# A change to a kernel

A Trainium2 kernel in raw Bass. Each change is traced through the code before it is run; then its result is given, and at the end why.

## The inputs

The reference program's inputs, by name, type and shape:

~~~text
L0_attn_x: float32 [4, 512, 256]
L0_attn_wq: float32 [256, 256]
L0_attn_wk: float32 [64, 256]
L0_attn_wv: float32 [64, 256]
L0_attn_wo: float32 [256, 256]
L0_ffn_SU_ug: float32 [256]
L0_ffn_SU_dp: float32 [1024]
L0_ffn_Wscale_ug: float32 [2048]
L0_ffn_Wscale_dp: float32 [256]
L0_ffn_W_up: float32 [1024, 256]
L0_ffn_W_gate: float32 [1024, 256]
L0_ffn_W_down: float32 [256, 1024]
L1_attn_weight_qkv: float32 [768, 256]
L1_attn_weight_out: float32 [256, 256]
L1_ffn_gate_weight: float32 [64, 256]
L1_ffn_e_score_correction_bias: float32 [64]
L1_ffn_gate_proj: float32 [64, 176, 256]
L1_ffn_up_proj: float32 [64, 176, 256]
L1_ffn_down_proj: float32 [64, 256, 176]
~~~

## The kernel

This version passes the check below. Parts that the changes do not touch are left out, as marked.

~~~python
import numpy as np
from contextlib import ExitStack
import concourse.bass as bass
from concourse import mybir
F32 = mybir.dt.float32
BF16 = mybir.dt.bfloat16
FP16 = mybir.dt.float16
U32 = mybir.dt.uint32
I32 = mybir.dt.int32
ALU = mybir.AluOpType
ACT = mybir.ActivationFunctionType
AX = mybir.AxisListType
P = 128
B, T, D = 4, 512, 256
TOK = B * T
NT = TOK // P
TPB = T // P
KD = D // P
EPS = 1e-5
H0, HKV, HD = 32, 8, 8
REP = H0 // HKV
QK = H0 * HD + HKV * HD
QKV = QK + HKV * HD
SCALE0 = HD ** -0.5
NP_ = 3
# ... lines 26 to 30 left out
NI0 = INTER0 // P
H1, DH1 = 16, 16
SCALE1 = DH1 ** -0.5
NE, TOPK, NG, TOPG = 64, 8, 8, 4
# ... lines 35 to 41 left out
NLOAD = NBLK + 4
# ... lines 43 to 50 left out
def sbuf(ctx, nc, name, shape, dt=F32):
    return ctx.enter_context(nc.sbuf_tensor(name, shape, dt))
def psum(ctx, nc, name, shape, dt=F32):
    return ctx.enter_context(nc.psum_tensor(name, shape, dt))
def sems(ctx, nc, *names):
    return [ctx.enter_context(nc.semaphore(n)) for n in names]
def prime(eng, *semaphores):
    for s in semaphores:
        eng.sem_inc(s, 1)
def apart(eng, sem):
    eng.sem_inc(sem, 1)
class Chain:
    def __init__(self, eng, sem):
        self.eng, self.sem, self.base, self.n = eng, sem, 0, 0
    def did(self, ins):
        ins.then_inc(self.sem, 1)
        self.n += 1
    def last(self):
        self.eng.wait_ge(self.sem, self.base + self.n)
    def step(self, ins):
        self.did(ins)
        self.last()
    def enter(self, i, per):
        self.start = self.n
        self.base = i * per
    def leave(self, count, per):
        assert self.n - self.start == per, (self.n - self.start, per)
        self.base, self.n = 0, self.start + count * per
def layer0(nc, t, x_sb, yn):
    ctx = ExitStack()
    with ctx:
# ... lines 82 to 91 stand in the diff
        causal = sbuf(ctx, nc, "a_causal", [P, P], BF16)
        mask = sbuf(ctx, nc, "a_mask", [P, T])
        w_qkv = sbuf(ctx, nc, "a_w_qkv", [P, KD, QKV])
# ... lines 95 to 103 stand in the diff
        mv = sbuf(ctx, nc, "a_mv", [P, NT, 2])
        var = sbuf(ctx, nc, "a_var", [P, NT])
        std = sbuf(ctx, nc, "a_std", [P, NT])
        rstd = sbuf(ctx, nc, "a_rstd", [P, NT])
        xnT = sbuf(ctx, nc, "a_xnT", [P, NX, KD, HALF])
        qk = sbuf(ctx, nc, "a_qk", [P, 2, QK])
# ... lines 110 to 117 stand in the diff
        qT = sbuf(ctx, nc, "a_qT", [RQ, NQ, HKV, T], BF16)
        kT = sbuf(ctx, nc, "a_kT", [RQ, 2, HKV, T], BF16)
        masked = sbuf(ctx, nc, "a_masked", [P, 2, T], BF16)
        headmax = sbuf(ctx, nc, "a_headmax", [P, 2, HKV, TPB])
        negmaxT = sbuf(ctx, nc, "a_negmaxT", [HKV * TPB, P])
        m_rest = sbuf(ctx, nc, "a_m_rest", [HKV * TPB, P])
        m_parts = sbuf(ctx, nc, "a_m_parts", [HKV * TPB, 2, NP_, P], BF16)
        probs = sbuf(ctx, nc, "a_probs", [P, HKV, 1280])
        y_raw = sbuf(ctx, nc, "a_y_raw", [P, T])
        rden = sbuf(ctx, nc, "a_rden", [P, TPB, 4])
        spare = probs[:, :, :].rearrange("p g c -> p (g c)")
        w_raw = spare[:, 0:4096].rearrange("p (k m i) -> p k m i", k=KD, m=2)
        wd_raw = spare[:, 4096:6144].rearrange("p (j d) -> p j d", d=D)
# ... lines 131 to 136 stand in the diff
        ps_t = psum(ctx, nc, "a_ps_t", [P, TPB, P])
        ps_f = psum(ctx, nc, "a_ps_f", [P, 512])
        ps_r = psum(ctx, nc, "a_ps_r", [P, 512])
        ps_parts = ps_r[:, :].bitcast(BF16).rearrange("p (m c) -> p m c", c=P)
        ps_h = (ps_f[:, :], ps_t[:, :, :].rearrange("p a c -> p (a c)"))
        (id_in, const_in, mask_in, ones_in, had_in, wgu_in, wd_in, wqkv_in, scale_in, dve_step, pool_step,
         had_ready, had_copied, down_had, down_copied, w_ready, v_clear, var_ready, std_ready, rstd_ready,
# ... lines 144 to 157 stand in the diff
        k_loaded = sems(ctx, nc, "a_k_loaded0", "a_k_loaded1")
        block = ctx.enter_context(nc.Block())
        UNITS = [[(0, 0)], [(3, 0), (1, P)], [(2, 0)]]
# ... lines 161 to 168 stand in the diff
        def parts_at(s):
            f = (s - 2) // 8 + EARLY - 1
            return f if s % 8 == 2 and f < NT else None
# ... lines 172 to 184 stand in the diff
            def store(f):
# ... lines 186 to 214 stand in the diff
                    sp.dma_start(qT[MROW + p:MROW + p + 1, n % NQ].rearrange("p g s -> p (g s)"),
# ... lines 216 to 222 stand in the diff
                if n:
                    load_maximum(n - 1)
                if n + TPB < NT:
# ... lines 226 to 238 stand in the diff
            q3 = qk[:, f % 2, :].rearrange("p (h c) -> p h c", c=HD)
            q4 = qk[:, f % 2, :].rearrange("p (h c r) -> p h c r", c=HD // 2, r=2)
            b4 = rot_b[:, :].rearrange("p (h c r) -> p h c r", c=HD // 2, r=2)
            cos = rope[:, f % TPB, 0:1, :].to_broadcast([P, QK // HD, HD])
            sin = rope[:, f % TPB, 1:2, :].rearrange("p a (c r) -> p a c r", r=2)
            ch.did(E.tensor_tensor(rot[:, :].rearrange("p (h c) -> p h c", c=HD), q3, cos, ALU.mult))
            for r in range(2):
                ch.did(E.tensor_tensor(b4[:, :, :, r], q4[:, :, :, 1 - r],
                                       sin[:, :, :, r].to_broadcast([P, QK // HD, HD // 2]), ALU.mult))
            ch.last()
# ... lines 249 to 297 stand in the diff
                    pool.wait_ge(m_in, (n - 1) * NP_ * 16)
                mp = m_parts[:, n % 2]
                nc.gpsimd.tensor_copy(mp[:, 0, :], negmaxT[:, :]).then_inc(m_split, 1)
                pool.wait_ge(m_split, n * NP_ + 1)
                nc.gpsimd.tensor_tensor(m_rest[:, :], negmaxT[:, :], mp[:, 0, :], ALU.subtract)\
                  .then_inc(m_rested, 1)
                pool.wait_ge(m_rested, n + 1)
                nc.gpsimd.tensor_copy(mp[:, 1, :], m_rest[:, :]).then_inc(m_split, 1)
                pool.wait_ge(m_split, n * NP_ + 2)
# ... lines 307 to 314 stand in the diff
                    split(n - 1)
                if f + 1 < NT:
                    normalize_x(nc.gpsimd, f + 1, xn_pool)
                if f < NT:
# ... lines 319 to 343 stand in the diff
                if n >= NX:
                    act.wait_ge(gu_ready, (n - NX + 1) * NI0)
                ps = ps_s[:, f % 2, 0:D] if f < EARLY else ps_r[:, 0:D]
                nc.scalar.activation(xnT[:, n % NX, :, f % 2 * P:(f % 2 + 1) * P],
                                     ps.rearrange("p (k c) -> p k c", k=KD), ACT.Copy).then_inc(xT_copied, 1)
            def copy_qkv(f):
                act.wait_ge(qkv_ready, f + 1)
                if f >= 2:
                    act.wait_ge(*rotated(f - 2))
                if f // TPB >= NV:
                    act.wait_ge(pv_done, (f // TPB - NV + 1) * 8)
                ps = ps_e[:, f % 2, :] if f < EARLY else ps_r[:, :]
                nc.scalar.activation(qk[:, f % 2, :], ps[:, 0:QK], ACT.Copy).then_inc(qkv_copied, 1)
                nc.scalar.activation(v_pad[:, f % (NV * TPB), :, 0:HD],
                                     ps[:, QK:QKV].rearrange("p (g d) -> p g d", d=HD),
                                     ACT.Copy).then_inc(qkv_copied, 1)
            def copy_parts(f):
                act.wait_ge(partsT_ready, f + 1)
# ... lines 362 to 384 stand in the diff
                nc.scalar.activation(w_gu[:, m, w, h * 512:(h + 1) * 512], ps_h[c % 2], ACT.Copy,
# ... lines 386 to 391 stand in the diff
                act.wait_ge(gu_ready, n * NI0 + i + 1)
                if n * NI0 + i >= 2:
                    act.wait_ge(h_ready, n * NI0 + i - 1)
                nc.scalar.activation(th[:, i % 2, :], ps_f[:, 0:HALF], ACT.Tanh,
                                     scale=half_g[:, i:i + 1]).then_inc(th_ready, 1)
            act.wait_ge(half_ready, 1)
            for s in range(END):
# ... lines 399 to 402 left out
                if y is not None:
                    act.wait_ge(pv_done, y + 1)
                    if y:
                        act.wait_ge(yT_ready, y)
                    nc.scalar.activation(y_raw[:, :], ps_y[:, :], ACT.Copy).then_inc(y_copied, 1)
                i = s - LAG
                if 0 <= i < HEADS:
# ... lines 410 to 416 stand in the diff
                        nc.scalar.activation(probs[:, i % HKV, UCOL[u]:UCOL[u + 1]],
                                             ps_e[:, (i * 3 + u) % 2, 0:w],
                                             ACT.Exp, scale=SCALE0).then_inc(exp_done, 1)
                f = front_at(s, 1)
# ... lines 421 to 429 left out
        def _(dve):
            V = nc.vector
            ch = Chain(dve, dve_step)
            def statistics(b0, b1):
                for f in range(b0 * TPB, b1 * TPB):
                    if f % TPB == 0:
                        dve.wait_ge(x_in[f // TPB], 16)
                    ch.did(V.bn_stats(stats[:, f, :], x_sb[:, f, :]))
                ch.last()
                for f in range(b0 * TPB, b1 * TPB):
                    ch.did(V.bn_aggr(mv[:, f, :], stats[:, f, :]))
                ch.last()
                s = slice(b0 * TPB, b1 * TPB)
                V.tensor_scalar(var[:, s], mv[:, s, 1], EPS, None, ALU.add).then_inc(var_ready, 1)
            def invert(b0, b1, n):
                s = slice(b0 * TPB, b1 * TPB)
# ... lines 446 to 468 stand in the diff
                if n >= 2:
                    dve.wait_ge(max_done, n - 1)
                for q, c in MUNITS[u]:
                    w = (q + 1) * P
# ... lines 473 to 476 left out
            def normalize(y):
                dve.wait_ge(yT_ready, y + 1)
                y4 = ps_t[:, :, :].rearrange("p a (j c) -> p a j c", c=VW)
                V.reciprocal(rden[:, :, :], y4[:, :, :, HD]).then_inc(den_ready, 1)
                dve.wait_ge(den_ready, y + 1)
# ... lines 482 to 484 left out
                V.tensor_tensor(o[:, :, G, :, h, :], y4[:, :, :, 0:HD],
                                rden[:, :, :].rearrange("p a (j c) -> p a j c", c=1)
                                .to_broadcast([P, TPB, 4, HD]), ALU.mult).then_inc(norm_done, 1)
            def gate(n, i):
                dve.wait_ge(th_ready, n * NI0 + i + 1)
                V.scalar_tensor_tensor(th[:, i % 2, :], th[:, i % 2, :], 1.0, ps_f[:, 0:HALF],
                                       ALU.add, ALU.mult).then_inc(g_ready, 1)
                if n and i == 0:
                    dve.wait_ge(down_ready, n * 2)
                dve.wait_ge(g_ready, n * NI0 + i + 1)
                V.scalar_tensor_tensor(hT[:, i, :], ps_f[:, HALF:2 * HALF], half_gu[:, i:i + 1],
                                       th[:, i % 2, :], ALU.mult, ALU.mult).then_inc(h_ready, 1)
            def add(n, i):
                f = n * 2 + i
                dve.wait_ge(down_ready, f + 1)
                V.tensor_tensor(x_sb[:, f, :], x_sb[:, f, :], ps_f[:, 0:D], ALU.add).then_inc(added, 1)
            for s in range(END):
# ... lines 502 to 504 left out
                if s % HKV == 1 and s > HKV and s // HKV <= STEPS:
                    n = s // HKV - 1
                    dve.wait_ge(mT_ready, n + 1)
                    if n:
                        dve.wait_ge(m_split, n * NP_)
# ... lines 510 to 514 left out
                if n is not None:
                    if c < NI0:
                        gate(n, c)
                    elif c % 2:
                        add(n, (c - NI0) // 2)
# ... lines 520 to 534 stand in the diff
                ps = ps_s[:, f % 2, :] if f < EARLY else ps_r[:, :]
                for k in range(KD):
                    ins = nc.tensor.transpose(ps[:, k * P:(k + 1) * P], yn[:, f, k * P:(k + 1) * P],
                                              ident[:, :])
                ins.then_inc(xT_ready, 1)
            def project(f):
# ... lines 541 to 545 left out
                    pe.wait_ge(staged, f)
                ps = ps_e[:, f % 2, :] if f < EARLY else ps_r[:, :]
                for k in range(KD):
                    ins = nc.tensor.matmul(ps[:, 0:QKV], xnT[:, f // 2 % NX, k, f % 2 * P:(f % 2 + 1) * P],
# ... lines 550 to 577 stand in the diff
            pe.wait_ge(wd_in, 16)
            wd = wd_raw.rearrange("p (c a) d -> p c (a d)", c=4)
            for c in range(4):
                if c >= 2:
                    pe.wait_ge(down_copied, c - 1)
                nc.tensor.matmul(ps_h[c % 2], had[:, 2, :], wd[:, c, :], start=True, stop=True)\
                  .then_inc(down_had, 1)
            pe.wait_ge(wgu_in, 32)
            pe.wait_ge(const_in, 48)
            for c in range(8):
                m, w, h = c // 4, c // 2 % 2, c % 2
                if c < 2:
                    pe.wait_ge(down_copied, 3 + c)
# ... lines 591 to 599 left out
            transpose_x(TPB)
            project(TPB)
            pe.wait_ge(ones_in, 32)
            def max_scores(i, u):
# ... lines 604 to 610 stand in the diff
                if x >= 2:
                    pe.wait_ge(max_done, x - 1)
                else:
                    pe.wait_ge(xT_copied, EARLY)
# ... lines 615 to 620 left out
            def key_scores(i, u):
                n, g = divmod(i, HKV)
                b = n // REP
                if g == 0 and u == 0:
                    pe.wait_ge(m_in, (n + 1) * NP_ * 16)
# ... lines 626 to 628 left out
                else:
                    pe.wait_ge(qkv_copied, EARLY * 2)
# ... lines 631 to 636 left out
                ins.then_inc(st_ready, 1)
            def values(y, u):
                n, G = divmod(y, 2)
                b = n // REP
                if u == 0:
                    if y:
                        pe.wait_ge(y_copied, y)
# ... lines 644 to 653 left out
            def transpose_y(y):
                pe.wait_ge(y_copied, y + 1)
                if y:
                    pe.wait_ge(norm_done, y)
# ... lines 658 to 661 left out
                ins.then_inc(yT_ready, 1)
            def transpose_max(n):
                pe.wait_ge(max_done, (n + 1) * HKV * 3)
# ... lines 665 to 667 left out
                if y > 0:
                    pe.wait_ge(norm_done, min(y, 2 * STEPS))
                if n:
                    pe.wait_ge(neg_ready, n)
                nc.tensor.transpose(ps_t[0:HKV * TPB, 0, :],
                                    headmax[:, n % 2].rearrange("p g a -> p (g a)"),
                                    ident[:, :]).then_inc(mT_ready, 1)
            def gate_up(n, i):
                if n * NI0 + i:
                    pe.wait_ge(h_ready, n * NI0 + i)
# ... lines 678 to 688 left out
            def down(n, i, part):
                f = n * 2 + i
                if part == 0:
                    pe.wait_ge(h_ready, (n + 1) * NI0)
# ... lines 693 to 699 stand in the diff
                if part:
                    ins.then_inc(down_ready, 1)
            for s in range(END):
# ... lines 703 to 737 left out
def layer1_front(nc, t, x_sb, yn, xT, logits):
    ctx = ExitStack()
    with ctx:
        ident = sbuf(ctx, nc, "c_ident", [P, P])
# ... lines 742 to 747 left out
        var = sbuf(ctx, nc, "c_var", [P, NT])
        std = sbuf(ctx, nc, "c_std", [P, NT])
# ... lines 750 to 754 left out
        (w_in, step, yT_ready, yT_copied, o_ready, x_added, var_ready, std_ready, rstd_ready, xn_ready,
         xn_stored, xT_ready, xT_copied, r_ready, r_copied) = sems(
# ... lines 757 to 761 left out
        def _(sp):
            sp.dma_start(ident[:, :], t["ident"]).then_inc(w_in, 16)
# ... lines 764 to 770 left out
        def _(pool):
            for n in range(NT):
                pool.wait_ge(rstd_ready, n // TPB + 1)
                nc.gpsimd.tensor_scalar(xn[:, n, :], x_sb[:, n, :], mv[:, n, 0:1], rstd[:, n:n + 1],
                                        ALU.subtract, ALU.mult).then_inc(xn_ready, 1)
        @block.scalar
        def _(act):
            def copy_yT(n):
                act.wait_ge(yT_ready, n + 1)
                if n >= 2:
                    act.wait_ge(o_ready, n - 1)
                nc.scalar.activation(yT[:, n % 2, :], ps_yT[:, n % 2, 0:D], ACT.Copy).then_inc(yT_copied, 1)
            def root(b):
                act.wait_ge(var_ready, b + 1)
                nc.scalar.activation(std[:, b * TPB:(b + 1) * TPB], var[:, b * TPB:(b + 1) * TPB],
                                     ACT.Sqrt).then_inc(std_ready, 1)
            def copy_xT(n):
                act.wait_ge(xT_ready, n + 1)
                nc.scalar.activation(xT[:, n, :], ps_xT[:, n % 2, 0:D], ACT.Copy).then_inc(xT_copied, 1)
            def copy_r(n):
                act.wait_ge(r_ready, n + 1)
                nc.scalar.activation(logits[:, n, :], ps_r[:, n % 2, 0:NE], ACT.Copy).then_inc(r_copied, 1)
# ... lines 793 to 806 left out
        def _(dve):
            ch = Chain(dve, step)
            V = nc.vector
            for b in range(B):
# ... lines 811 to 825 left out
                V.tensor_scalar(var[:, s], mv[:, s, 1], EPS, None, ALU.add).then_inc(var_ready, 1)
                dve.wait_ge(std_ready, b + 1)
                V.reciprocal(rstd[:, s], std[:, s]).then_inc(rstd_ready, 1)
        @block.tensor
        def _(pe):
            pe.wait_ge(w_in, 48)
            def transpose_y(n):
# ... lines 833 to 837 left out
                ins.then_inc(yT_ready, 1)
# ... lines 839 to 875 left out
def layer1_routing(nc, t, logits, xT, qkv1, block_expert, expert_f, inv, dst, last):
    ctx = ExitStack()
    with ctx:
        NOH, POOL = 10, 5
        w_qkv = sbuf(ctx, nc, "d_w_qkv", [P, KD, 3 * D])
# ... lines 881 to 895 left out
        row = sbuf(ctx, nc, "d_row", [P, NLOAD])
# ... lines 897 to 940 left out
        def _(sp):
# ... lines 942 to 956 left out
            sp.dma_start(t["blocks"].rearrange("(c p) -> p c", p=P), be_i[:, :],
                         allow_slow_non_contiguous=True).then_inc(be_out, 16)
            sp.dma_start(t["blocks_f"].rearrange("(c p) -> p c", p=P), be[:, :],
                         allow_slow_non_contiguous=True).then_inc(be_out, 16)
# ... lines 961 to 968 left out
        def _(pool):
# ... lines 970 to 975 left out
        def _(act):
# ... lines 977 to 982 left out
        def _(dve):
# ... lines 984 to 1049 left out
            src = 0
            for k in range(6):
# ... lines 1052 to 1054 left out
                src = 1 + k % 2
# ... lines 1056 to 1095 left out
        def _(pe):
# ... lines 1097 to 1112 left out
            for a in range(2):
# ... lines 1114 to 1116 left out
                last = (a + 1) * half - 1
# ... lines 1118 to 1131 left out
            rest = {24: (14, 0), 48: (14, 1), 72: (15, 0), 96: (15, 1)}
# ... lines 1133 to 1141 left out
def layer1_experts(nc, t, x_sb, qkv1, block_expert, expert_f, inv, dst, last):
    ctx = ExitStack()
    with ctx:
        NS, NW, NY, NQ = 8, 8, 4, 4
        LEAD, NF = 2, 6
        PAIRS = B * (B + 1) // 2
        ident = sbuf(ctx, nc, "e_ident", [P, P])
# ... lines 1149 to 1179 left out
        x_in = sems(ctx, nc, *(f"e_x_in{i}" for i in range(NS)))
# ... lines 1181 to 1184 left out
        (dve_step, summed, x_done_a, x_done_b, stored) = sems(
            ctx, nc, "e_dve_step", "e_summed", "e_x_done_a", "e_x_done_b", "e_stored")
# ... lines 1187 to 1201 left out
        def part(j):
            n, x = divmod(j, BPN)
            if x < 4 * B:
                return n, x // 4, x % 4
            x -= 4 * B + 1
            if x < 0:
                return n, B - 1, 5
            return (n, x // 7, 6 + x % 7) if x < 7 * B else (n, 0, None)
        @block.sync
        def _(sp):
# ... lines 1212 to 1240 left out
        def _(pool):
# ... lines 1242 to 1261 left out
        def _(act):
# ... lines 1263 to 1268 left out
            def copy_y(j):
# ... lines 1270 to 1273 left out
                nc.scalar.activation(y[:, j % NY, :], ps_y[:, 0:D], ACT.Copy,
                                     scale=weight[:, j % NQ:j % NQ + 1]).then_inc(y_copied, 1)
            for j in range(NBLK + 2):
# ... lines 1277 to 1283 left out
                if k == 5:
                    act.wait_ge(s_ready, n * B + B)
                    nc.scalar.activation(e1[:, :, :], s1[:, :, :], ACT.Exp,
                                         scale=SCALE1).then_inc(e_ready, 1)
# ... lines 1288 to 1294 left out
        def _(dve):
# ... lines 1296 to 1300 left out
            def weigh(j):
# ... lines 1302 to 1305 left out
                V.scalar_tensor_tensor(pick[:, :], iota[:, :], expert_f[:, j:j + 1],
                                       x[:, j % NS, D:ROW], ALU.is_equal, ALU.mult,
                                       accum_out=weight[:, j % NQ:j % NQ + 1]).then_inc(weighed, 1)
            def gate(j):
# ... lines 1310 to 1312 left out
                V.tensor_tensor(h[:, j % 2, :], sg[:, j % 2, :], ps_gu[:, j % 2, INTER1:2 * INTER1],
                                ALU.mult).then_inc(h_ready, 1)
# ... lines 1315 to 1319 left out
            def attention(n, l, k):
# ... lines 1321 to 1333 left out
                if k == 3:
                    ch.step(V.tensor_reduce(mx[:, :], s.rearrange("p m h -> p h m"),
                                            AX.X, ALU.max))
                    V.tensor_tensor(s, s,
                                    mx[:, :].rearrange("p (a h) -> p a h", a=1).to_broadcast([P, m, H1]),
                                    ALU.subtract).then_inc(s_ready, 1)
# ... lines 1340 to 1353 left out
                if k == 8:
                    V.tensor_reduce(y1[:, :], prod[:, 0:m, :].rearrange("p m d -> p d m"),
                                    AX.X, ALU.add).then_inc(y1_ready, 1)
# ... lines 1357 to 1381 left out
        def _(pe):
            pe.wait_ge(const_in, 48)
            def transpose_x(j):
                pe.wait_ge(x_in[j % NS], (j // NS + 1) * 16)
# ... lines 1386 to 1393 left out
            def gate_up(j, expert):
                pe.wait_ge(xT_copied, j + 1)
                pe.wait_ge(w_ready, expert + 1)
# ... lines 1397 to 1410 left out
            def down(j, expert):
                pe.wait_ge(hT_copied, j + 1)
                if j:
                    pe.wait_ge(y_copied, j)
# ... lines 1415 to 1422 left out
            for j in range(NBLK + 2):
# ... lines 1424 to 1435 left out
                if k == 9:
                    pe.wait_ge(y1_ready, n * B + l + 1)
# ... lines 1438 to 1440 left out
                    ins.then_inc(yT_ready, 1)
                if k == 10:
                    pe.wait_ge(yT_copied, n * B + l + 1)
# ... lines 1444 to 1457 left out
def kernel_program(nc, t):
    ctx = ExitStack()
    with ctx:
        x_sb = sbuf(ctx, nc, "x_sb", [P, NT, D])
# ... lines 1462 to 1465 left out
        dst = sbuf(ctx, nc, "dst", [P, NLOAD], U32)
        block_expert = sbuf(ctx, nc, "block_expert", [1, 2 * P], I32)
        expert_f = sbuf(ctx, nc, "expert_f", [P, 2 * P])
        last = sbuf(ctx, nc, "last", [1, NE], I32)
# ... lines 1470 to 1474 left out
def constants():
# ... lines 1476 to 1481 left out
    causal = np.where(np.arange(P)[None, :] > np.arange(P)[:, None], -3e38, 0.0)
    c["mask"] = np.concatenate([np.zeros((P, T - P)), causal], axis=1).astype(np.float32)
    c["causal"] = causal.T.astype(np.dtype("bfloat16"))
    before = np.arange(P)[:, None] < np.arange(P)[None, :]
# ... lines 1486 to 1504 left out
def kernel(**inputs):
    import numpy as _np
    import concourse.bacc as _bacc
    from concourse import mybir as _mybir
    from concourse.bass_utils import run_bass_kernel_spmd as _run
# ... lines 1510 to 1524 stand in the diff
    given["e_down"] = a["L1_ffn_down_proj"].reshape(NE, D, 2, HI1).transpose(0, 3, 2, 1)
    nc = _bacc.Bacc("TRN2", target_bir_lowering=False, num_devices=1)
    arrays, t = {}, {}
    for name, v in given.items():
        arrays[name] = _np.ascontiguousarray(v)
# ... lines 1530 to 1537 left out
~~~

## The check

Each version is built for the chip and then run in the instruction-level simulator with its race detector on. The run must end, and the outputs must be finite and agree with the reference within bounds. A version can fail by a data race, a semaphore race, a deadlock, NaN or inf, wrong values, a read of memory that it has not written, or a refusal by the build. The simulator fills memory that was never written with NaN and refuses most reads of bytes that still belong to an earlier tile.

## Change 1, to the kernel above

~~~diff
--- before.py
+++ after.py
@@ -82,10 +82,11 @@
         HEADS = B * H0 // REP * REP
         STEPS = HEADS // HKV
         LAG, END = 12, HEADS + 12 + 5
-        EARLY = TPB + 1
+        EARLY, OWN = TPB + 1, TPB
+        FFN0 = 1
         HALF = T // 2
         NQ, NV, NX = 3, 3, 3
-        STEPS_R = 10
+        STEPS_R, NS_ = 7, NP_ * 2 + 2
         RQ = MROW + NP_
         ident = sbuf(ctx, nc, "a_ident", [P, P])
         identb = sbuf(ctx, nc, "a_identb", [P, P], BF16)
@@ -95,9 +96,8 @@
         rope = sbuf(ctx, nc, "a_rope", [P, TPB, 2, HD])
         w_gu = sbuf(ctx, nc, "a_w_gu", [P, KD, 2, INTER0])
         w_down = sbuf(ctx, nc, "a_w_down", [P, NI0, D])
-        su_ug = sbuf(ctx, nc, "a_su_ug", [P, KD])
-        su_dp = sbuf(ctx, nc, "a_su_dp", [P, NI0])
-        ws_ug = sbuf(ctx, nc, "a_ws_ug", [P, 2, NI0])
+        scales = sbuf(ctx, nc, "a_scales", [P, KD + 3 * NI0])
+        warm = sbuf(ctx, nc, "a_warm", [P, 1])
         half_g = sbuf(ctx, nc, "a_half_g", [P, NI0])
         half_gu = sbuf(ctx, nc, "a_half_gu", [P, NI0])
         stats = sbuf(ctx, nc, "a_stats", [P, NT, 6])
@@ -110,8 +110,8 @@
         rot = sbuf(ctx, nc, "a_rot", [P, QK])
         rot_b = sbuf(ctx, nc, "a_rot_b", [P, QK])
         rest = sbuf(ctx, nc, "a_rest", [P, QK])
-        parts = sbuf(ctx, nc, "a_parts", [P, 2, NP_ * QK], BF16)
-        stage = sbuf(ctx, nc, "a_stage", [P, 2, NP_ * 2 + 2, P], BF16)
+        parts = sbuf(ctx, nc, "a_parts", [P, 2, NS_ * P], BF16)
+        stage = sbuf(ctx, nc, "a_stage", [P, 2, NS_, P], BF16)
         v_pad = sbuf(ctx, nc, "a_v_pad", [P, NV * TPB, HKV, VW])
         th = sbuf(ctx, nc, "a_th", [P, 2, HALF])
         hT = sbuf(ctx, nc, "a_hT", [P, NI0, HALF])
@@ -131,6 +131,8 @@
         wd_a = spare[:, 6144:8192].rearrange("p (j d) -> p j d", d=D)
         had = spare[:, 8192:8576].rearrange("p (a c) -> p a c", c=P)
         ws_dp = spare[:, 8576:8832]
+        su_ug, su_dp = scales[:, 0:KD], scales[:, KD:KD + NI0]
+        ws_ug = scales[:, KD + NI0:KD + 3 * NI0].rearrange("p (m i) -> p m i", m=2)
         ps_s = psum(ctx, nc, "a_ps_s", [P, 2, 512])
         ps_e = psum(ctx, nc, "a_ps_e", [P, 2, 512])
         ps_y = psum(ctx, nc, "a_ps_y", [P, 512])
@@ -144,14 +146,14 @@
          xn_dve, xn_pool, xT_ready, xT_copied, qkv_ready, qkv_copied, parts_dve, parts_pool,
          partsT_ready, staged, gu_ready, th_ready, g_ready, h_ready, down_ready, added,
          max_ready, max_done, mT_ready, neg_ready, m_rested, m_split, m_in, st_ready, exp_done, pv_done,
-         y_copied, yT_ready, den_ready, norm_done, rot_dve, rot_pool, half_ready) = sems(
+         y_copied, yT_ready, den_ready, norm_done, rot_dve, rot_pool, half_ready, warm_set, pad_set) = sems(
             ctx, nc, *("a_" + s for s in (
                 "id_in const_in mask_in ones_in had_in wgu_in wd_in wqkv_in scale_in dve_step pool_step "
                 "had_ready had_copied down_had down_copied w_ready v_clear var_ready std_ready rstd_ready "
                 "xn_dve xn_pool xT_ready xT_copied qkv_ready qkv_copied parts_dve parts_pool "
                 "partsT_ready staged gu_ready th_ready g_ready h_ready down_ready added "
                 "max_ready max_done mT_ready neg_ready m_rested m_split m_in st_ready exp_done pv_done "
-                "y_copied yT_ready den_ready norm_done rot_dve rot_pool half_ready").split()))
+                "y_copied yT_ready den_ready norm_done rot_dve rot_pool half_ready warm_set pad_set").split()))
         x_in = sems(ctx, nc, *(f"a_x_in{b}" for b in range(B)))
         q_loaded = sems(ctx, nc, *(f"a_q_loaded{i}" for i in range(NQ)))
         stored = sems(ctx, nc, "a_stored0", "a_stored1")
@@ -161,8 +163,8 @@
         UCOL = [0, 512, 1024, 1280]
         MUNITS = [[(3, 0)], [(2, 0), (0, 3 * P)], [(1, 0)]]
         def ffn_at(s):
-            n, c = divmod(s, 16)
-            return (n, c) if 0 <= s < 16 * 2 * B and c < 12 else (None, None)
+            n, c = divmod(s - FFN0, 16)
+            return (n, c) if 0 <= n < 2 * B and c < 12 else (None, None)
         def front_at(s, c):
             f = s // 8 + EARLY
             return f if s >= 0 and s % 8 == c and f < NT else None
@@ -172,13 +174,31 @@
         def group_at(s, c):
             n = s - LAG - 4 - c
             return n // 4 if n >= 0 and n % 4 == 0 and n < HEADS else None
+        def part_rows(b, h0, h1):
+            return t["qk_parts"][b].rearrange("m p s -> (m p) s")[h0 * NP_ * HD:h1 * NP_ * HD]
+        def load_k(eng, b):
+            if b >= 2:
+                eng.wait_ge(st_ready, (b - 1) * 32 * 3)
+            for j in range(NP_):
+                for i in range(NP_):
+                    r = (j * NP_ + i) * HD
+                    eng.dma_start(kT[r:r + HD, b % 2],
+                                  part_rows(b, H0, H0 + HKV).rearrange("(h j d) s -> j d h s", j=NP_, d=HD)[j])\
+                       .then_inc(k_loaded[b % 2], 16)
         @block.sync
         def _(sp):
+            def load_x(b):
+                sp.dma_start(x_sb[:, TPB * b:TPB * (b + 1), :],
+                             t["x"][T * b:T * (b + 1), :].rearrange("(i p) d -> p i d", p=P))\
+                  .then_inc(x_in[b], 16)
+            load_x(1)
             sp.dma_start(had, t["had"]).then_inc(had_in, 16)
             sp.dma_start(wd_raw, t["w_downT"].rearrange("(j p) d -> p j d", p=P)).then_inc(wd_in, 16)
             for m, name in enumerate(("w_gateT", "w_upT")):
                 sp.dma_start(w_raw[:, :, m, :],
                              t[name].rearrange("(k p) i -> p k i", p=P)).then_inc(wgu_in, 16)
+            load_x(2)
+            load_x(3)
             sp.dma_start(mask[:, :], t["mask"]).then_inc(mask_in, 16)
             for r in range(2):
                 sp.dma_start(kT[MROW:RQ, r], t["ones"].to_broadcast([NP_, HKV, T])).then_inc(ones_in, 16)
@@ -186,29 +206,15 @@
                 sp.wait_ge(staged, f + 1)
                 sp.dma_start(t["qk_parts"][f // TPB, :, :, f % TPB * P:(f % TPB + 1) * P]
                              .rearrange("m p s -> p m s"), stage[:, f % 2]).then_inc(stored[f % 2], 16)
-            def load_k(b):
-                for r in range(2):
-                    sp.wait_ge(stored[r], (b + 1) * TPB // 2 * 16)
-                if b >= 2:
-                    sp.wait_ge(st_ready, (b - 1) * 32 * 3)
-                for i in range(NP_):
-                    for j in range(NP_):
-                        r = (i * NP_ + j) * HD
-                        slot, row = ((6, 0), (7, 0), (7, 64))[j]
-                        sp.dma_start(kT[r:r + HD, b % 2],
-                                     t["qk_parts"][b, slot, row:row + HKV * HD]
-                                     .rearrange("(h d) s -> d h s", d=HD)).then_inc(k_loaded[b % 2], 16)
             def load_q(n):
                 b, h = divmod(n, REP)
                 if n >= NQ:
                     sp.wait_ge(st_ready, (n - NQ + 1) * HKV * 3)
-                for i in range(NP_):
-                    for j in range(NP_):
-                        r = (i * NP_ + j) * HD
-                        sp.dma_start(qT[r:r + HD, n % NQ],
-                                     t["qk_parts"][b, 2 * i:2 * i + 2]
-                                     .rearrange("m (g h d) s -> h d (m g) s", d=HD, h=REP)[h])\
-                          .then_inc(q_loaded[n % NQ], 16)
+                for j in range(NP_):
+                    r = j * NP_ * HD
+                    sp.dma_start(qT[r:r + NP_ * HD, n % NQ],
+                                 part_rows(b, 0, H0).rearrange("(g h x) s -> h x g s", h=REP, x=NP_ * HD)[h])\
+                      .then_inc(q_loaded[n % NQ], 16)
             def load_maximum(n):
                 sp.wait_ge(m_split, (n + 1) * NP_)
                 for p in range(NP_):
@@ -216,7 +222,8 @@
                                  m_parts[:, n % 2, p, :]).then_inc(m_in, 16)
             for f in range(TPB):
                 store(f)
-            load_k(0)
+            for r in range(2):
+                sp.wait_ge(stored[r], TPB // 2 * 16)
             for n in range(NQ):
                 load_q(n)
             for n in range(STEPS + 1):
@@ -226,13 +233,15 @@
                     store(n + TPB)
                 m = n + 1
                 if m % TPB == 0 and m < STEPS:
-                    load_k(m // TPB)
+                    for r in range(2):
+                        sp.wait_ge(stored[r], (m + TPB) // 2 * 16)
+                    load_k(sp, m // TPB)
                 if NQ <= m < STEPS:
                     load_q(m)
         def rotated(f):
-            return (rot_dve, f * STEPS_R + 3) if f < EARLY else (rot_pool, (f - EARLY) * STEPS_R + 3)
+            return (rot_dve, f * STEPS_R + 3) if f < OWN else (rot_pool, (f - OWN) * STEPS_R + 3)
         def rotate(eng, E, f, did, done):
-            n = 0 if f < EARLY else EARLY
+            n = 0 if f < OWN else OWN
             ch = Chain(eng, did)
             ch.base = (f - n) * STEPS_R
             eng.wait_ge(qkv_copied, (f + 1) * 2)
@@ -249,49 +258,22 @@
             ch.step(E.tensor_tensor(rot[:, :], rot[:, :], rot_b[:, :], ALU.add))
             if f >= 2:
                 eng.wait_ge(partsT_ready, f - 1)
-            nq, nk = H0 * HD, HKV * HD
-            def part(p):
-                return ((parts[:, f % 2, p * nq:(p + 1) * nq], slice(0, nq)),
-                        (parts[:, f % 2, NP_ * nq + p * nk:NP_ * nq + (p + 1) * nk], slice(nq, QK)))
-            for o, c in part(0):
-                ch.did(E.tensor_copy(o, rot[:, c]))
-            ch.last()
-            for o, c in part(0):
-                ch.did(E.tensor_tensor(rest[:, c], rot[:, c], o, ALU.subtract))
-            ch.last()
-            for o, c in part(1):
-                ch.did(E.tensor_copy(o, rest[:, c]))
-            ch.last()
-            for (o, c), (o1, _) in zip(part(2), part(1)):
-                ins = E.tensor_tensor(o, rest[:, c], o1, ALU.subtract)
-                ins.then_inc(done, 1)
-            eng.wait_ge(done, (f - n + 1) * 2)
+            heads = parts[:, f % 2, 0:NP_ * QK].rearrange("p (h i d) -> p h i d", i=NP_, d=HD)
+            rot3, rest3 = (x[:, :].rearrange("p (h d) -> p h d", d=HD) for x in (rot, rest))
+            ch.step(E.tensor_copy(heads[:, :, 0, :], rot3))
+            ch.step(E.tensor_tensor(rest3, rot3, heads[:, :, 0, :], ALU.subtract))
+            ch.step(E.tensor_copy(heads[:, :, 1, :], rest3))
+            E.tensor_tensor(heads[:, :, 2, :], rest3, heads[:, :, 1, :], ALU.subtract).then_inc(done, 1)
+            eng.wait_ge(done, f - n + 1)
         def normalize_x(E, f, done):
             E.tensor_scalar(yn[:, f, :], x_sb[:, f, :], mv[:, f, 0:1], rstd[:, f:f + 1],
                             ALU.subtract, ALU.mult).then_inc(done, 1)
         @block.gpsimd
         def _(pool):
+            pool.memset(parts[:, :, NP_ * QK:], 0.0).then_inc(pad_set, 1)
             pool.memset(v_pad[:, :, :, :], 0.0).then_inc(v_clear, 1)
             pool.wait_ge(v_clear, 1)
             pool.memset(v_pad[:, :, :, HD:HD + 1], 1.0).then_inc(v_clear, 1)
-            PRE = 6 + NI0
-            ch = Chain(pool, pool_step)
-            pool.wait_ge(down_copied, 4)
-            src, dst = wd_a, wd_raw
-            for h in (1, 2, 4):
-                a = src.rearrange("p (u r h) d -> p u r (h d)", r=2, h=h)
-                o = dst.rearrange("p (u r h) d -> p u r (h d)", r=2, h=h)
-                ch.did(nc.gpsimd.tensor_tensor(o[:, :, 0, :], a[:, :, 0, :], a[:, :, 1, :], ALU.add))
-                ch.step(nc.gpsimd.tensor_tensor(o[:, :, 1, :], a[:, :, 0, :], a[:, :, 1, :], ALU.subtract))
-                src, dst = dst, src
-            pool.wait_ge(scale_in, 64)
-            for j in range(NI0):
-                ch.did(nc.gpsimd.tensor_scalar(dst[:, j, :], src[:, j, :], su_dp[:, j:j + 1], None,
-                                               ALU.mult))
-            ch.last()
-            assert ch.n == PRE
-            scale = ws_dp.rearrange("p (a d) -> p a d", a=1).to_broadcast([P, NI0, D])
-            nc.gpsimd.tensor_tensor(w_down[:, :, :], dst, scale, ALU.mult).then_inc(w_ready, 1)
             def split(n):
                 pool.wait_ge(neg_ready, n + 1)
                 if n >= 2:
@@ -307,8 +289,11 @@
                 nc.gpsimd.tensor_tensor(mp[:, 2, :], m_rest[:, :], mp[:, 1, :], ALU.subtract)\
                   .then_inc(m_split, 1)
             pool.wait_ge(rstd_ready, 2)
+            normalize_x(nc.gpsimd, TPB, xn_pool)
             normalize_x(nc.gpsimd, EARLY, xn_pool)
-            pool.wait_ge(parts_dve, EARLY * 2)
+            pool.wait_ge(parts_dve, OWN)
+            rotate(pool, nc.gpsimd, TPB, rot_pool, parts_pool)
+            pool.wait_ge(rstd_ready, 3)
             for n in range(STEPS + 1):
                 f = n + EARLY
                 if n:
@@ -319,25 +304,16 @@
                     rotate(pool, nc.gpsimd, f, rot_pool, parts_pool)
         @block.scalar
         def _(act):
-            for b in range(B):
-                act.dma_start(x_sb[:, TPB * b:TPB * (b + 1), :],
-                              t["x"][T * b:T * (b + 1), :].rearrange("(i p) d -> p i d", p=P))\
-                   .then_inc(x_in[b], 16)
-                if b == 0:
-                    act.dma_start(ident[:, :], t["ident"]).then_inc(id_in, 16)
-                    for c0, c1, name in ((0, H0 * HD, "wqT"), (H0 * HD, QK, "wkT"), (QK, QKV, "wvT")):
-                        act.dma_start(w_qkv[:, :, c0:c1],
-                                      t[name].rearrange("(k p) i -> p k i", p=P)).then_inc(wqkv_in, 16)
-                    act.dma_start(rope[:, :, :, :], t["rope"]).then_inc(const_in, 16)
-                    act.dma_start(identb[:, :], t["identb"]).then_inc(const_in, 16)
-                    act.dma_start(causal[:, :], t["causal"]).then_inc(const_in, 16)
-                    act.dma_start(su_ug[:, :], t["su_ug"].rearrange("(k p) -> p k", p=P),
-                                  allow_slow_non_contiguous=True).then_inc(scale_in, 16)
-                    act.dma_start(su_dp[:, :], t["su_dp"].rearrange("(k p) -> p k", p=P),
-                                  allow_slow_non_contiguous=True).then_inc(scale_in, 16)
-                    act.dma_start(ws_ug[:, :, :], t["ws_ug"].rearrange("(m i p) -> p m i", p=P, m=2),
-                                  allow_slow_non_contiguous=True).then_inc(scale_in, 16)
-                    act.dma_start(ws_dp, t["ws_dp"].partition_broadcast(P)).then_inc(scale_in, 16)
+            act.dma_start(x_sb[:, 0:TPB, :], t["x"][0:T, :].rearrange("(i p) d -> p i d", p=P)).then_inc(x_in[0], 16)
+            act.dma_start(ident[:, :], t["ident"]).then_inc(id_in, 16)
+            act.dma_start(w_qkv[:, :, :], t["w_qkv0T"].rearrange("(k p) i -> p k i", p=P)).then_inc(wqkv_in, 16)
+            act.dma_start(rope[:, :, :, :], t["rope"]).then_inc(const_in, 16)
+            act.dma_start(identb[:, :], t["identb"]).then_inc(const_in, 16)
+            act.dma_start(causal[:, :], t["causal"]).then_inc(const_in, 16)
+            act.dma_start(scales[:, :], t["scales"]).then_inc(scale_in, 16)
+            act.dma_start(ws_dp, t["ws_dp"]).then_inc(scale_in, 16)
+            act.wait_ge(warm_set, 1)
+            nc.scalar.activation(warm[:, :], warm[:, :], ACT.Sqrt).then_inc(warm_set, 1)
             def copy_xT(f):
                 act.wait_ge(xT_ready, f + 1)
                 n = f // 2
@@ -362,23 +338,27 @@
                 if f >= 2:
                     act.wait_ge(stored[f % 2], f // 2 * 16)
                 nc.scalar.activation(stage[:, f % 2], ps_parts, ACT.Copy).then_inc(staged, 1)
-            act.wait_ge(var_ready, 1)
-            nc.scalar.activation(std[:, 0:TPB], var[:, 0:TPB], ACT.Sqrt).then_inc(std_ready, 1)
+            def root(b0, b1, n):
+                act.wait_ge(var_ready, n)
+                nc.scalar.activation(std[:, b0 * TPB:b1 * TPB], var[:, b0 * TPB:b1 * TPB], ACT.Sqrt)\
+                   .then_inc(std_ready, 1)
+            def copy_down(c):
+                act.wait_ge(down_had, c + 1)
+                nc.scalar.activation(wd_a[:, 2 * c:2 * c + 2, :],
+                                     ps_h[c % 2].rearrange("p (j d) -> p j d", d=D),
+                                     ACT.Copy).then_inc(down_copied, 1)
+            root(0, 1, 1)
             for f in range(TPB):
                 copy_xT(f)
             act.wait_ge(v_clear, 2)
             for f in range(2):
                 copy_qkv(f)
-            act.wait_ge(var_ready, 2)
-            nc.scalar.activation(std[:, TPB:NT], var[:, TPB:NT], ACT.Sqrt).then_inc(std_ready, 1)
-            for f in range(2, TPB):
-                copy_qkv(f)
+            root(1, 2, 2)
+            copy_qkv(2)
             for c in range(4):
-                act.wait_ge(down_had, c + 1)
-                nc.scalar.activation(wd_a[:, 2 * c:2 * c + 2, :],
-                                     ps_h[c % 2].rearrange("p (j d) -> p j d", d=D),
-                                     ACT.Copy).then_inc(down_copied, 1)
-            act.wait_ge(scale_in, 64)
+                copy_down(c)
+            copy_qkv(3)
+            act.wait_ge(scale_in, 32)
             for c in range(8):
                 m, w, h = c // 4, c // 2 % 2, c % 2
                 act.wait_ge(had_ready, c + 1)
@@ -386,6 +366,10 @@
                                      scale=su_ug[:, m:m + 1]).then_inc(had_copied, 1)
                 if c % 2:
                     copy_parts(c // 2)
+            for r in range(2):
+                act.wait_ge(stored[r], TPB // 2 * 16)
+            load_k(act, 0)
+            root(2, B, 3)
             copy_xT(TPB)
             copy_qkv(TPB)
             def tanh(n, i):
@@ -410,7 +394,7 @@
                     if i >= 8:
                         act.wait_ge(pv_done, i // 4 - 1)
                     elif i == 0:
-                        act.wait_ge(w_ready, 1)
+                        act.wait_ge(w_ready, 2)
                     for u in range(3):
                         act.wait_ge(st_ready, i * 3 + u + 1)
                         w = UCOL[u + 1] - UCOL[u]
@@ -446,23 +430,44 @@
                 dve.wait_ge(std_ready, n)
                 V.reciprocal(rstd[:, s], std[:, s]).then_inc(rstd_ready, 1)
                 dve.wait_ge(rstd_ready, n)
+            V.memset(warm[:, :], 1.0).then_inc(warm_set, 1)
             statistics(0, 1)
             invert(0, 1, 1)
             for f in range(TPB):
                 normalize_x(V, f, xn_dve)
-            statistics(1, B)
+            statistics(1, 2)
             dve.wait_ge(const_in, 48)
             rotate(dve, V, 0, rot_dve, parts_dve)
-            invert(1, B, 2)
-            normalize_x(V, TPB, xn_dve)
-            for f in range(1, EARLY):
+            invert(1, 2, 2)
+            for f in range(1, OWN):
                 rotate(dve, V, f, rot_dve, parts_dve)
-            dve.wait_ge(scale_in, 64)
+            statistics(2, B)
+            invert(2, B, 3)
+            dve.wait_ge(scale_in, 32)
             V.tensor_scalar(half_g[:, :], ws_ug[:, 1, :], 0.5, None, ALU.mult).then_inc(half_ready, 1)
             dve.wait_ge(half_ready, 1)
             V.tensor_tensor(half_gu[:, :], half_g[:, :], ws_ug[:, 0, :], ALU.mult).then_inc(half_ready, 1)
             dve.wait_ge(half_ready, 2)
             dve.wait_ge(mask_in, 16)
+            def down_piece(n):
+                if n == 0:
+                    dve.wait_ge(down_copied, 4)
+                if n < 6:
+                    h, src, dst = 1 << n // 2, (wd_a, wd_raw, wd_a)[n // 2], (wd_raw, wd_a, wd_raw)[n // 2]
+                    a = src.rearrange("p (u r h) d -> p u r (h d)", r=2, h=h)
+                    o = dst.rearrange("p (u r h) d -> p u r (h d)", r=2, h=h)
+                    ch.step(V.tensor_tensor(o[:, :, n % 2, :], a[:, :, 0, :], a[:, :, 1, :],
+                                            ALU.subtract if n % 2 else ALU.add))
+                elif n < 8:
+                    s = slice((n - 6) * 4, (n - 5) * 4)
+                    ch.step(V.tensor_tensor(wd_raw[:, s, :], wd_raw[:, s, :],
+                                            su_dp[:, s].rearrange("p (j a) -> p j a", a=1)
+                                            .to_broadcast([P, 4, D]), ALU.mult))
+                else:
+                    s = slice((n - 8) * 4, (n - 7) * 4)
+                    V.tensor_tensor(w_down[:, s, :], wd_raw[:, s, :],
+                                    ws_dp.rearrange("p (a d) -> p a d", a=1).to_broadcast([P, 4, D]),
+                                    ALU.mult).then_inc(w_ready, 1)
             def max_unit(i, u):
                 n = i * 3 + u
                 dve.wait_ge(max_ready, n + 1)
@@ -520,15 +525,19 @@
                 if s < HEADS:
                     max_unit(s, 1)
                     max_unit(s, 2)
+                for n in range(*((0, 2), (2, 4))[s] if s < 2 else (s + 2, min(s + 3, 10))):
+                    down_piece(n)
         @block.tensor
         def _(pe):
             def transpose_x(f):
+                if f < OWN:
+                    pe.wait_ge(xn_dve, f + 1)
+                else:
+                    pe.wait_ge(xn_pool, f - OWN + 1)
                 if f < EARLY:
-                    pe.wait_ge(xn_dve, f + 1)
                     if f >= 2:
                         pe.wait_ge(xT_copied, f - 1)
                 else:
-                    pe.wait_ge(xn_pool, f - EARLY + 1)
                     if f >= 6:
                         pe.wait_ge(qkv_copied, f * 2)
                     pe.wait_ge(staged, min(f - 1, TPB))
@@ -550,28 +559,22 @@
                                            w_qkv[:, k, :], start=(k == 0), stop=(k == KD - 1))
                 ins.then_inc(qkv_ready, 1)
             def parts_T(f):
-                if f < EARLY:
-                    pe.wait_ge(parts_dve, (f + 1) * 2)
+                if f < OWN:
+                    pe.wait_ge(parts_dve, f + 1)
                 else:
-                    pe.wait_ge(parts_pool, (f - EARLY + 1) * 2)
+                    pe.wait_ge(parts_pool, f - OWN + 1)
                 if f >= TPB:
                     pe.wait_ge(xT_copied, min(f + 2, NT))
                 if f:
                     pe.wait_ge(staged, f)
-                for p in range(NP_):
-                    for m in range(2):
-                        nc.tensor.transpose(ps_parts[:, p * 2 + m, :],
-                                            parts[:, f % 2, (p * 2 + m) * P:(p * 2 + m + 1) * P],
-                                            identb[:, :])
-                for p in range(2):
-                    ins = nc.tensor.transpose(ps_parts[:, NP_ * 2 + p, :],
-                                              parts[:, f % 2, NP_ * H0 * HD + p * HKV * HD:
-                                                    NP_ * H0 * HD + (p + 2) * HKV * HD], identb[:, :])
+                for m in range(NS_):
+                    ins = nc.tensor.transpose(ps_parts[:, m, :], parts[:, f % 2, m * P:(m + 1) * P], identb[:, :])
                 ins.then_inc(partsT_ready, 1)
             pe.wait_ge(id_in, 16)
+            pe.wait_ge(pad_set, 1)
             for f in range(TPB):
                 transpose_x(f)
-            pe.wait_ge(wqkv_in, 48)
+            pe.wait_ge(wqkv_in, 16)
             for f in range(TPB):
                 project(f)
             pe.wait_ge(had_in, 16)
@@ -604,7 +607,7 @@
                 n, g = divmod(i, HKV)
                 b = n // REP
                 if g == 0 and u == 0:
-                    pe.wait_ge(q_loaded[n % NQ], (n // NQ + 1) * 9 * 16)
+                    pe.wait_ge(q_loaded[n % NQ], (n // NQ + 1) * NP_ * 16)
                     if n % REP == 0:
                         pe.wait_ge(k_loaded[b % 2], (b // 2 + 1) * 9 * 16)
                 x = i * 3 + u
@@ -693,7 +696,7 @@
                     if i:
                         pe.wait_ge(added, f)
                     if f == 0:
-                        pe.wait_ge(w_ready, 1)
+                        pe.wait_ge(w_ready, 2)
                 for k in range(part * 4, part * 4 + 4):
                     ins = nc.tensor.matmul(ps_f[:, 0:D], hT[:, k, i * P:(i + 1) * P], w_down[:, k, :],
                                            start=(k == 0), stop=(k == NI0 - 1))
@@ -1510,15 +1513,15 @@
     a = {k: _np.asarray(v) for k, v in inputs.items()}
     given = constants()
     given["x"] = a["L0_attn_x"].reshape(TOK, D)
-    for name, key in (("wqT", "L0_attn_wq"), ("wkT", "L0_attn_wk"), ("wvT", "L0_attn_wv"),
-                      ("woT", "L0_attn_wo"), ("w_upT", "L0_ffn_W_up"), ("w_gateT", "L0_ffn_W_gate"),
+    given["w_qkv0T"] = _np.concatenate([a[key].T for key in ("L0_attn_wq", "L0_attn_wk", "L0_attn_wv")], axis=1)
+    for name, key in (("woT", "L0_attn_wo"), ("w_upT", "L0_ffn_W_up"), ("w_gateT", "L0_ffn_W_gate"),
                       ("w_downT", "L0_ffn_W_down"), ("w_qkv1T", "L1_attn_weight_qkv"),
                       ("wo1T", "L1_attn_weight_out"), ("routerT", "L1_ffn_gate_weight")):
         given[name] = a[key].T
-    for name, key in (("su_ug", "L0_ffn_SU_ug"), ("su_dp", "L0_ffn_SU_dp"),
-                      ("ws_ug", "L0_ffn_Wscale_ug"), ("ws_dp", "L0_ffn_Wscale_dp"),
-                      ("router_bias", "L1_ffn_e_score_correction_bias")):
-        given[name] = a[key]
+    given["router_bias"] = a["L1_ffn_e_score_correction_bias"]
+    given["scales"] = _np.concatenate([a[key].reshape(-1, P).T for key in
+                                       ("L0_ffn_SU_ug", "L0_ffn_SU_dp", "L0_ffn_Wscale_ug")], axis=1)
+    given["ws_dp"] = _np.broadcast_to(a["L0_ffn_Wscale_dp"], (P, D))
     given["e_gu"] = _np.concatenate(
         [a[key].reshape(NE, INTER1, KD, P).transpose(0, 3, 2, 1)
          for key in ("L1_ffn_gate_proj", "L1_ffn_up_proj")], axis=-1)
~~~

### Trace

1. The hunks in order.
- Constants: `OWN = TPB` = 4, `FFN0 = 1`, `STEPS_R` 10 to 7, `NS_` = 8.
- `scales` replaces three scale tiles; `warm` is new; `parts` becomes [P, 2, 1024].
- `warm_set` and `pad_set` are new semaphores.
- `ffn_at` shifts by one step.
- `part_rows` and `load_k(eng, b)` are new; the x loads of b = 1, 2 and 3 move to sync; `load_q` issues 3 DMAs instead of 9.
- `rotate` writes a head-major layout and increments `done` once.
- Pool gains the pad memset, `normalize_x(TPB)` and `rotate(TPB)`, and loses the w_down transform.
- ACT: merged loads, a warm Sqrt, `root` in three parts, reordered copies, `load_k(act, 0)`, a wait on `w_ready` 2.
- DVE: statistics in three parts, `down_piece` inside the loop.
- PE: new counts and 8 uniform transposes.
- Host: `w_qkv0T`, `scales`, broadcast `ws_dp`.

2. Layout of parts. QK = 256 + 64 = 320, so NP_*QK = 960 and the tile has 1024 columns. Are columns 960 to 1023 written before `transpose(ps_parts[:, m, :], parts[:, f % 2, m * P:(m + 1) * P]` reads them at m = 7? Pool's first instruction is `memset(parts[:, :, NP_ * QK:], 0.0)` with `pad_set`, over both slots, and PE has `wait_ge(pad_set, 1)` first. `rotate` writes only 0:960, so the zeros stay. The output is 8 × 128 bf16 = 2048 bytes, one bank.

3. DRAM rows. Row (m p) is column h*24 + i*8 + d. K heads 32 to 39 take rows 768 to 959. `"(h j d) s -> j d h s"` gives [8, 8, 512], matching `kT[r:r+HD, b%2]`; block (j, i) holds K part j. `load_q` takes rows 0 to 767 as g=8, h=4, x=24 and writes 24 rows at j*24, so block (j, i) holds Q part i. All nine products appear once. The old view had head g*4+h, and so has the new one.

4. Counts for these loads. PE waits `(n // NQ + 1) * NP_ * 16` on q_loaded, and three DMAs give 48. k_loaded keeps nine, 144. Can b = 2 on sync mix with b = 0 on ACT, both in k_loaded[0]? Sync first waits `st_ready` ≥ 96, which PE reaches only after its own wait for 144. ACT waits both `stored` at 32 before reading DRAM, and sync does the same before load_q(0). At m = 4 sync waits (4+4)//2*16 = 64, meaning f = 0,2,4,6 and 1,3,5,7. The Trainium skill page on DMA says only a full count means landed data; each wait uses full counts.

5. Chain counts in rotate. Three multiplies, one add, then copy, subtract, copy: 7 = STEPS_R. The last subtract increments `done`. DVE handles f = 0..3, giving parts_dve = 4; PE waits f+1. Pool handles f = 4 onward: parts_pool 1 for f = 4, 2 for f = 5; PE waits f-OWN+1. ACT's `rotated(3)` is 24 on rot_dve, and `rotated(4)` is 3 on rot_pool. Both follow the three reads of qk. Pool shares rot and rest with DVE; `pool.wait_ge(parts_dve, OWN)` is DVE's last access, which also carries the `const_in` dependency on rope.

6. Normalization. xn_pool: 4 gives 1, 5 gives 2, 6 gives 3 at n = 0; PE waits 1, 2, 3. Files 4 to 7 need rstd_ready 2, waited first. File 8 and later need 3, waited before the loop. Could that wait cycle? DVE's `invert(2, B, 3)` needs ACT's `root(2, B, 3)`, which follows load_k(0), which needs stores 0 to 3. Those need DVE rotates 0 to 3, which come before statistics(2, B). Pool is in none of these. PE's transpose_x(4) needs only rstd_ready 2. Pool's rotate(4) needs qkv_copied 10 and partsT_ready 3, both from ACT and PE before their loops. No cycle.

7. ACT order at start. DVE memsets `warm` first, so warm_set 1 arrives. root(1,2,2) precedes copy_qkv(2), while DVE's invert(1,2,2) precedes rotate(1), which copy_qkv(3) needs through rotated(1). The four copy_down calls before copy_qkv(3) need PE's down matmuls, which come after project(3). project(3) uses ps_e slot 1, emptied by copy_qkv(1), already issued. The remaining had and parts copies proceed in pairs; DVE's rotate(3) needs partsT_ready 2, which ACT's copies allow. This drains.

8. down_piece. The range gives s=0: 0,1; s=1: 2,3; s=2..7: 4..9; s≥8 is empty. h = 1, 2, 4 and the buffers go wd_a to wd_raw, to wd_a, to wd_raw, add before subtract. Pieces 6 and 7 scale wd_raw elementwise in place with a wait each. Pieces 8 and 9 write w_down's halves and raise w_ready to 2. Piece 0 waits down_copied 4, so PE has finished reading wd_raw. Does an exponential overwrite the alias `probs` early? ACT's first is at s = 12 after `wait_ge(w_ready, 2)`, raised after all reads of wd_raw and ws_dp.

9. The FFN shift. With s = 1 first, gates run at s = 1..8 and down at 9..12; w_ready 2 is issued at s = 7, so PE's wait is met. The last is n = 7, c = 11 at s = 124, below END = 145. s = 0 gives n = -1, rejected. Slot reuse in xnT: file 6 waits gu_ready 8, from gate_up(0, 7) at s = 8, which needs h_ready 7 from DVE's gate(0, 6), also at s = 8. The ACT fragment `f = front_at(s, 1)` stands after the exponentials, suggesting the copy is at s = 9; its call and PE's order are left out, so a same-step cycle cannot be fully excluded.

10. Scales. Columns 0:2, 2:10 and 10:26 match `reshape(-1, P).T`, including (m i) for ug. Two DMAs give scale_in 32; ACT and DVE wait 32. wqkv_in has one DMA, 16. const_in still has three, 48. w_qkv0T is [256, 384] in q, k, v order. The x loads raise each x_in[b] once. SBUF growth is a few hundred bytes and two semaphores are added; a total cannot be formed from the printed lines.

11. Operands. Strided bf16 writes on VectorE and GpSimd go to SBUF; GpSimd touches no PSUM. The broadcast of `su_dp` is a view of written bytes. DMAs on ACT and sync neither cast nor transpose.

12. Weighing. No fault is found. The riskiest new access is the late transform in the memory of `probs`, closed by `act.wait_ge(w_ready, 2)`, followed by the FFN shift against hidden call order. The forecast is a pass.

Verdict before the run: it passes the check (chance of passing: 86 in 100).

### Result

The version passed the check. It also gave the right result on a Trainium2 chip.

## Why change 1 passed

A near version deadlocked:

~~~text
DeadlockException: Deadlock detected!
simulate(): machine quiescent with 12 timeline(s) still parked — deadlock:
  Core 0: PE waits for ACT, ACT waits for PE.
  Core 0: PE is stuck at I-4152 (EventSemaphore, just before kernel.py:571): a_xT_copied (Sem123) is 6 and must be >= 7. ACT I-729 (Activation, kernel.py:323) would add 1, but ACT is stuck at it; 9 more instructions would add to it.
  Core 0: ACT is stuck at I-729 (Activation, kernel.py:323): a_gu_ready (Sem130) is 6 and must be >= 8. PE I-4166 (Matmult, kernel.py:688) would add 1, but comes 13 instructions after I-4152, where PE is stuck; 57 more instructions would add to it.
[cut]
~~~

From that version to this one:

~~~diff
--- before.py
+++ after.py
@@ -84,5 +84,5 @@
         LAG, END = 12, HEADS + 12 + 5
         EARLY, OWN = TPB + 1, TPB
-        FFN0 = 4
+        FFN0 = 1
         HALF = T // 2
         NQ, NV, NX = 3, 3, 3
@@ -526,6 +526,6 @@
                     max_unit(s, 1)
                     max_unit(s, 2)
-                if s < 10:
-                    down_piece(s)
+                for n in range(*((0, 2), (2, 4))[s] if s < 2 else (s + 2, min(s + 3, 10))):
+                    down_piece(n)
         @block.tensor
         def _(pe):
~~~

The place that could most easily break is the shifted FFN schedule against the reuse of `xnT`. ACT's `copy_xT(6)` has n = 3 and waits for `gu_ready` (3 - 3 + 1) * 8 = 8, so `gate_up(0, 7)` must be issued before PE first waits for that copy. `parts_T(5)` waits `xT_copied` min(5 + 2, 16) = 7, and `parts_at` puts it at s = 10.

With `FFN0 = 1`, `divmod(s - FFN0, 16)` puts `gate_up(0, 7)` at s = 8, two steps earlier. The same spacing holds for the last case: file 14 needs 40 at s = 72, and `parts_T(13)` stands at s = 74.

The near version had `FFN0 = 4`, which moves that gate to s = 11, behind PE's wait. Its message matches: `a_xT_copied` is 6 and must reach 7, while ACT sits at the copy with `a_gu_ready` at 6, needing 8. Six gates are c = 0 to 5, done by s = 9, so PE stopped in s = 10. The matmult that would raise `a_gu_ready` from 6 to 7 comes 13 instructions after PE's wait, and the one for 8 later still.

The rule comes from code and message: in-order queues must not each wait for an increment queued behind the other's wait. The earlier start also needs `w_ready` 2 for `down` at s = 9; the paired `down_piece` range issues the last piece at s = 7.

The trace in hindsight. Step 9 decided it: it found "file 6 waits gu_ready 8, from gate_up(0, 7) at s = 8". Step 9 stopped short of the other side, `parts_T(5)` waiting for `xT_copied` 7 at s = 10, although `parts_at` and that wait are printed. It left the cycle open, citing left-out call order, and step 12 ranked the `probs` alias above it. The simulator and chip passes settle that this order does not hang. Step 10 left the SBUF total open; the build settles it. Step 9's placement of the copy at s = 9 was inferred from `front_at(s, 1)`, with its call left out. The near version was not run on a chip as far as shown.

To carry over. When a change shifts one software-pipelined stage by some steps, find for each slot-reuse wait the step that issues its last increment, and check that it comes before the step where that engine waits on the blocked consumer.
